# A change to a kernel

A Trainium2 kernel in Tile for eight cores. Each change is traced through the code before it is run; then its result is given, and at the end why.

## The inputs

From the reference program:

~~~python
kernel_name = 'mk_prb_d1_jaxref_r8_e9d5bd'
_drawn_inputs = setup_float32
def setup_float32(seed: int=0):
    np.random.seed(seed)
    _w = jnp.asarray
    def _L0_attn_setup():
        import jax, jax.numpy as jnp
        import numpy as np
        EMB, KDIM, B, S = (128, 64, 8, 256)
        key = jax.random.key(0)
        kx, kq, kk, kv1, kv2 = jax.random.split(key, 5)
        def xavier(k, shape):
            fan_in, fan_out = shape
            lim = (6.0 / (fan_in + fan_out)) ** 0.5
            return jax.random.uniform(k, shape, jnp.float32, -lim, lim)
        return {'x': jax.random.normal(kx, (B, S, EMB), jnp.float32), 'w_q': xavier(kq, (EMB, KDIM)), 'w_k': xavier(kk, (EMB, KDIM)), 'w_v1': xavier(kv1, (EMB, KDIM)), 'w_v2': xavier(kv2, (KDIM, EMB))}
    _L0_attn_in = _L0_attn_setup()
    def _L0_ffn_setup():
        import jax, jax.numpy as jnp
        import numpy as np
        E = 16
        H = 128
        F = 256
        TOP_K = 1
        B, S = (2, 128)
        key = jax.random.key(0)
        ks = jax.random.split(key, 7)
        s = 0.02
        return {'hidden_states': jax.random.normal(ks[0], (B, S, H), jnp.float32), 'w_router': jax.random.normal(ks[1], (E, H), jnp.float32) * s, 'gate_up_proj': jax.random.normal(ks[2], (E, H, 2 * F), jnp.float32) * s, 'down_proj': jax.random.normal(ks[3], (E, F, H), jnp.float32) * s, 'w_gate': jax.random.normal(ks[4], (F, H), jnp.float32) * s, 'w_up': jax.random.normal(ks[5], (F, H), jnp.float32) * s, 'w_down': jax.random.normal(ks[6], (H, F), jnp.float32) * s}
    _L0_ffn_in = _L0_ffn_setup()
    _d = {'L0_attn_x': _L0_attn_in['x'], 'L0_attn_w_q': _L0_attn_in['w_q'], 'L0_attn_w_k': _L0_attn_in['w_k'], 'L0_attn_w_v1': _L0_attn_in['w_v1'], 'L0_attn_w_v2': _L0_attn_in['w_v2'], 'L0_ffn_w_router': _L0_ffn_in['w_router'], 'L0_ffn_gate_up_proj': _L0_ffn_in['gate_up_proj'], 'L0_ffn_down_proj': _L0_ffn_in['down_proj'], 'L0_ffn_w_gate': _L0_ffn_in['w_gate'], 'L0_ffn_w_up': _L0_ffn_in['w_up'], 'L0_ffn_w_down': _L0_ffn_in['w_down']}
    _x0 = _d['L0_attn_x']
    _d['L0_attn_x'] = jax.random.normal(jax.random.fold_in(jax.random.key(0), 1), (4, 1024, 128), dtype=_x0.dtype)
    del _x0
    return _d
def setup_float32(seed=0):
    import zlib
    import numpy as np
    out = dict(_drawn_inputs(seed))
    spreads = {}
    factors = {'L0_ffn_w_router': 8.0,
     'L0_ffn_gate_up_proj': 8.0,
     'L0_ffn_down_proj': 8.0,
     'L0_ffn_w_gate': 6.961,
     'L0_ffn_w_up': 6.905,
     'L0_ffn_w_down': 6.879}
    for name, (base, spread) in spreads.items():
        noise = np.random.default_rng([zlib.crc32(name.encode()), seed]).standard_normal(out[name].shape)
        drawn = base * np.exp(spread * noise) if base else spread * noise
        out[name] = jnp.asarray(drawn.astype(out[name].dtype))
    for name, factor in factors.items():
        out[name] = (out[name] * factor).astype(out[name].dtype)
    return out
def setup_inputs():
    return {k: jnp.asarray(v).astype(jnp.bfloat16) for k, v in setup_float32(0).items()}
~~~

## The kernel

This version passes the check below.

~~~python
import concourse.bass as bass
import concourse.tile as tile
from concourse import mybir
from concourse.libnrt import (
    PhysicalAddress,
    get_dma_mask_from_physical,
    logical_to_physical_core_id,
)
F32 = mybir.dt.float32
BF = mybir.dt.bfloat16
I16 = mybir.dt.int16
I32 = mybir.dt.int32
ACT = mybir.ActivationFunctionType
OP = mybir.AluOpType
AX = mybir.AxisListType
NEG = -1.0e30
EPS = 1e-5
MAGIC = 12582912.0
def input_shard_spec():
    return {"L0_attn_x": (("core_a", "core_b"), None, None)}
def kernel(tc, ins, outs):
    nc = tc.nc
    x = ins["L0_attn_x"]
    out = outs[0]
    import contextlib
    with contextlib.ExitStack() as st:
        cst = st.enter_context(tc.sbuf_pool(name="cst", bufs=1))
        wk = st.enter_context(tc.sbuf_pool(name="wk", bufs=1))
        ps = st.enter_context(tc.psum_pool(name="ps", bufs=4))
        ps2 = st.enter_context(tc.psum_pool(name="ps2", bufs=2))
        st.enter_context(
            tc.manual_schedule(
                engines={
                    mybir.EngineType.PE, mybir.EngineType.Activation, mybir.EngineType.DVE,
                    mybir.EngineType.SP, mybir.EngineType.Pool,
                }
            )
        )
        uid = [0]
        def bank(dtype=F32, shape=(128, 512)):
            uid[0] += 1
            return ps.tile(list(shape), dtype, name=f"bk{uid[0]}", tag="bk")
        def warm(dst, n):
            for _ in range(n):
                nc.tensor.matmul(dst, ones[:], ones[:], start=True, stop=True)
        def pair(dtype=F32, w=512):
            uid[0] += 1
            return ps2.tile([128, 2, w], dtype, name=f"pr{uid[0]}", tag="pr")
        def sb(name, shape, dtype=BF):
            return wk.tile(list(shape), dtype, name=name)
        xa = sb("xa", [128, 4, 2, 128])
        nc.sync.dma_start(out=xa[:], in_=x[0].rearrange("(j p two) e -> p j two e", two=2, p=128))
        wr = sb("wr", [16, 128])
        nc.scalar.dma_start(out=wr[:], in_=ins["L0_ffn_w_router"][:, :])
        nc.scalar.preload_act_table_set("natural_log_exp_and_others")
        wqkv = sb("wqkv", [128, 3, 64])
        nc.sync.dma_start(out=wqkv[:, 0, :], in_=ins["L0_attn_w_q"][:, :])
        nc.sync.dma_start(out=wqkv[:, 1, :], in_=ins["L0_attn_w_k"][:, :])
        nc.sync.dma_start(out=wqkv[:, 2, :], in_=ins["L0_attn_w_v1"][:, :])
        wv2 = sb("wv2", [64, 128])
        nc.sync.dma_start(out=wv2[:], in_=ins["L0_attn_w_v2"][:, :])
        wsh = sb("wsh", [128, 6, 128])
        nc.sync.dma_start(
            out=wsh[:, 0:2, :], in_=ins["L0_ffn_w_gate"].rearrange("(p c) h -> p c h", c=2)
        )
        nc.sync.dma_start(
            out=wsh[:, 2:4, :], in_=ins["L0_ffn_w_up"].rearrange("(p c) h -> p c h", c=2)
        )
        wdn = sb("wdn", [128, 256])
        nc.sync.dma_start(out=wdn[:], in_=ins["L0_ffn_w_down"][:, :])
        W = sb("W", [128, 16, 768])
        nc.sync.dma_start(
            out=W[:, :, 0:512], in_=ins["L0_ffn_gate_up_proj"].rearrange("e h f -> h e f")
        )
        nc.sync.dma_start(
            out=W[:, :, 512:768].rearrange("p e (c h) -> p e c h", c=2),
            in_=ins["L0_ffn_down_proj"].rearrange("e (p c) h -> p e c h", c=2),
        )
        gat = [wk.tile([128, 4, 2, 128], BF, name=f"gat{j}") for j in range(4)]
        for j in range(4):
            nc.vector.memset(gat[j][:], 0.0)
        hv = nc.vector.partition_id() % 2
        ha = nc.scalar.partition_id() % 2
        hp = nc.gpsimd.partition_id() % 2
        def mk(name, shape, dtype, fill):
            t = cst.tile(list(shape), dtype, name=name)
            nc.gpsimd.memset(t[:], fill)
            return t
        ones = mk("ones", [128, 128], BF, 1.0)
        idb = cst.tile([128, 128], BF, name="idb")
        nc.gpsimd.affine_select(idb[:], ones[:], [[-1, 128]], OP.is_equal, 0.0, base=0, channel_multiplier=1)
        cen = cst.tile([128, 128], BF, name="cen")
        nc.gpsimd.memset(cen[:], -1.0 / 128)
        nc.gpsimd.affine_select(cen[:], cen[:], [[-1, 128]], OP.not_equal, 127.0 / 128, base=0, channel_multiplier=1)
        eps = mk("eps", [128, 1], F32, EPS)
        one1 = mk("one1", [128, 1], F32, 1.0)
        rst = mk("rst", [128, 4, 16], F32, 1.0)
        nc.gpsimd.memset(rst[:, :, 0:1], 0.0)
        lt = cst.tile([128, 128], BF, name="lt")
        nc.gpsimd.affine_select(lt[:], ones[:], [[1, 128]], OP.is_gt, 0.0, base=0, channel_multiplier=-1)
        base8 = cst.tile([128, 4, 16], BF, name="base8")
        nc.gpsimd.iota(base8[:], [[0, 4], [8, 16]], base=0, channel_multiplier=0, allow_small_or_imprecise_dtypes=True)
        npc = cst.tile([128, 1], F32, name="npc")
        nc.gpsimd.iota(npc[0:64, :], [[0, 1]], base=0, channel_multiplier=-1, allow_small_or_imprecise_dtypes=True)
        nc.gpsimd.iota(npc[64:128, :], [[0, 1]], base=-1024, channel_multiplier=-1, allow_small_or_imprecise_dtypes=True)
        zer = mk("zer", [128, 128], BF, 0.0)
        mm = cst.tile([128, 2, 128], BF, name="mm")
        nc.gpsimd.affine_select(mm[:, 0, :], zer[:], [[-1, 128]], OP.is_gt, NEG, base=0, channel_multiplier=1)
        nc.gpsimd.affine_select(mm[:, 1, :], zer[:], [[-1, 128]], OP.is_ge, NEG, base=0, channel_multiplier=1)
        mo = cst.tile([128, 128], BF, name="mo")
        nc.gpsimd.tensor_copy(mo[:], mm[:, bass.ds(hp, 1), :].rearrange("p o k -> p (o k)"))
        iot = cst.tile([128, 16, 64], I16, name="iot")
        nc.gpsimd.iota(iot[:], [[1024, 16], [1, 64]], base=0, channel_multiplier=0)
        vaug = cst.tile([128, 8, 129], BF, name="vaug")
        nc.gpsimd.memset(vaug[:, :, 128:129], 1.0)
        onesf = mk("onesf", [128, 128], F32, 1.0)
        idf = cst.tile([128, 128], F32, name="idf")
        nc.gpsimd.affine_select(idf[:], onesf[:], [[-1, 128]], OP.is_equal, 0.0, base=0, channel_multiplier=1)
        io2 = cst.tile([128, 896], I16, name="io2")
        nc.gpsimd.iota(io2[:], [[1, 896]], base=0, channel_multiplier=0)
        npo = cst.tile([128, 7], F32, name="npo")
        nc.gpsimd.iota(npo[:], [[-128, 7]], base=0, channel_multiplier=-1, allow_small_or_imprecise_dtypes=True)
        av = pair()
        wm = av[:, 1, 0:128]
        warm(wm, 15)
        t_wr = bank(BF, (128, 1024))
        nc.tensor.transpose(t_wr[:, 0:16], wr[:], idb[0:16, 0:16])
        xo = sb("xo", [128, 4, 128])
        xt = sb("xt", [128, 4, 128])
        nc.vector.tensor_copy(xo[:], xa[:, :, bass.ds(hv, 1), :].rearrange("p j o e -> p j (o e)"))
        nc.scalar.copy(xt[:], xa[:, :, bass.ds(1 - ha, 1), :].rearrange("p j o e -> p j (o e)"))
        srcs = (xo, xt)
        def two(name, shape, dtype=F32):
            return [sb(f"{name}{u}", shape, dtype) for u in range(2)]
        bs, dd, d2, m2, sv, var, lnv, rs, nmr = (
            two(n, [128, 4, 6] if n == "bs" else [128, 4])
            for n in ("bs", "dd", "d2", "m2", "sv", "var", "lnv", "rs", "nmr")
        )
        xs = two("xs", [128, 4, 128], BF)
        xn = xs[0]
        xnT = two("xnT", [128, 4, 128], BF)
        def bn(u, j):
            nc.vector.bn_stats(bs[u][:, j, :], srcs[u][:, j, :])
        def stat(u, k):
            b = bs[u]
            if k == 0:
                nc.vector.tensor_sub(dd[u][:], b[:, :, 1], b[:, :, 4])
                nc.vector.tensor_add(sv[u][:], b[:, :, 2], b[:, :, 5])
            elif k == 1:
                nc.vector.scalar_tensor_tensor(d2[u][:], dd[u][:], 0.25, dd[u][:], OP.mult, OP.mult)
            elif k == 2:
                nc.vector.scalar_tensor_tensor(var[u][:], sv[u][:], 1.0 / 128, d2[u][:], OP.mult, OP.add)
                nc.vector.tensor_add(m2[u][:], b[:, :, 1], b[:, :, 4])
            else:
                nc.vector.scalar_tensor_tensor(nmr[u][:], m2[u][:], -0.5, rs[u][:], OP.mult, OP.mult)
        def rsq(u):
            nc.scalar.activation(lnv[u][:], var[u][:], ACT.Ln, bias=eps[:])
            nc.scalar.activation(rs[u][:], lnv[u][:], ACT.Exp, scale=-0.5)
        def norm(eng, u, j):
            eng.tensor_scalar(
                xs[u][:, j, :], srcs[u][:, j, :], rs[u][:, j : j + 1], nmr[u][:, j : j + 1], OP.mult, OP.add
            )
        def transp(u):
            t_n = bank(BF, (128, 1024))
            for j in range(4):
                nc.tensor.transpose(t_n[:, j * 128 : (j + 1) * 128], xs[u][:, j, :], idb[:])
                if u == 0:
                    warm(wm, 4)
            nc.scalar.copy(xnT[u][:], t_n[:, 0:512].rearrange("p (a b) -> p a b", a=4))
        bn(0, 0)
        bn(0, 1)
        wr0 = sb("wr0", [128, 16])
        nc.vector.tensor_copy(wr0[:], t_wr[:, 0:16])
        t_x = bank(BF, (128, 1024))
        for j in range(4):
            nc.tensor.transpose(t_x[:, j * 128 : (j + 1) * 128], xo[:, j, :], idb[:])
        xrT = sb("xrT", [128, 512])
        nc.scalar.copy(xrT[:], t_x[:, 0:512])
        wcp = bank()
        nc.tensor.matmul(wcp[:, 0:16], cen[:], wr0[:], start=True, stop=True)
        wrT = sb("wrT", [128, 32])
        warm(wm, 2)
        bn(0, 2)
        bn(0, 3)
        nc.vector.tensor_copy(wrT[:, 0:16], wcp[:, 0:16])
        stat(0, 0)
        nc.vector.tensor_sub(wrT[:, 16:32], wcp[:, 0:16], wrT[:, 0:16])
        stat(0, 1)
        bn(1, 0)
        stat(0, 2)
        t_qkv = bank(BF, (128, 1024))
        for i in range(3):
            nc.tensor.transpose(t_qkv[0:64, i * 128 : (i + 1) * 128], wqkv[:, i, :], idb[:])
        wT = sb("wT", [64, 3, 128])
        nc.scalar.copy(wT[:], t_qkv[0:64, 0:384].rearrange("p (a b) -> p a b", a=3))
        rsq(0)
        for j in (1, 2, 3):
            bn(1, j)
        lg = bank()
        for j in range(4):
            for i in range(2):
                nc.tensor.matmul(
                    lg[:, j * 16 : j * 16 + 16], xrT[:, j * 128 : (j + 1) * 128], wrT[:, 16 * i : 16 * i + 16],
                    start=(i == 0), stop=(i == 1),
                )
        l = lg[:, 0:64].rearrange("p (j e) -> p j e", j=4)
        warm(wm, 2)
        nc.tensor.matmul(av[:, 0, 0:128], wT[:, 0, :], wT[:, 1, :], start=True, stop=True)
        nc.tensor.matmul(av[:, 0, 128:256], wT[:, 2, :], wv2[:], start=True, stop=True)
        A = sb("A", [128, 128])
        nc.scalar.mul(A[:], av[:, 0, 0:128], 0.125)
        t_s = pair(BF, 1024)
        for i in range(4):
            nc.tensor.transpose(t_s[:, 0, i * 128 : (i + 1) * 128], wsh[:, i, :], idb[:])
        wshT = sb("wshT", [128, 4, 128])
        nc.scalar.copy(wshT[:], t_s[:, 0, 0:512].rearrange("p (a b) -> p a b", a=4))
        av2 = bank()
        wm = av2[:, 0:128]
        warm(wm, 10)
        stat(1, 0)
        stat(0, 3)
        stat(1, 1)
        norm(nc.vector, 0, 0)
        stat(1, 2)
        rsq(1)
        for j in (1, 2, 3):
            norm(nc.vector, 0, j)
        xoT = xnT[0][:].rearrange("p a b -> p (a b)")
        mx = sb("mx", [128, 4], F32)
        oh0 = sb("oh0", [128, 4, 16], F32)
        cum = sb("cum", [128, 64], F32)
        oh = sb("oh", [128, 4, 16], BF)
        Wv = sb("Wv", [128, 128])
        nc.scalar.copy(Wv[:], av[:, 0, 128:256])
        sg = sb("sg", [128, 4], F32)
        sc = sb("sc", [128, 4], F32)
        nc.vector.reduce_max(mx[:], l, axis=AX.X)
        nc.vector.tensor_mul(sg[:], mx[:], rs[0][:])
        nc.scalar.activation(sg[:], sg[:], ACT.Exp, scale=-1.0)
        transp(0)
        wdv = wdn[:].rearrange("p (f c) -> p c f", c=2)
        for c in range(2):
            nc.tensor.transpose(t_s[:, 1, c * 128 : (c + 1) * 128], wdv[:, c, :], idb[:])
        wdT = sb("wdT", [128, 2, 128])
        nc.scalar.copy(wdT[:], t_s[:, 1, 0:256].rearrange("p (a b) -> p a b", a=2))
        warm(wm, 8)
        stat(1, 3)
        for j in (2, 3):
            norm(nc.gpsimd, 1, j)
        nc.vector.tensor_tensor(oh0[:], l, mx[:].unsqueeze(2).broadcast_to([128, 4, 16]), OP.is_ge)
        norm(nc.vector, 1, 0)
        nc.vector.tensor_tensor_scan(
            cum[:], rst[:].rearrange("p j e -> p (j e)"), oh0[:].rearrange("p j e -> p (j e)"), 0.0, OP.mult, OP.add
        )
        norm(nc.vector, 1, 1)
        nc.vector.tensor_scalar(sg[:], sg[:], 1.0, None, OP.add)
        ohf = oh[:].rearrange("p j e -> p (j e)")
        nc.vector.scalar_tensor_tensor(
            ohf, cum[:], 1.0, oh0[:].rearrange("p j e -> p (j e)"), OP.is_equal, OP.mult
        )
        nc.vector.reciprocal(sc[:], sg[:])
        qp = bank()
        nc.tensor.matmul(qp[:], A[:], xoT, start=True, stop=True)
        qA = sb("qA", [128, 512])
        nc.scalar.copy(qA[:], qp[:])
        rk = bank()
        b8f = base8[:].rearrange("p j e -> p (j e)")
        nc.tensor.matmul(rk[:, 0:64], ones[:], b8f, start=True, stop=False)
        nc.tensor.matmul(rk[:, 0:64], lt[:], ohf, start=False, stop=False)
        for s_ in (1, 2, 3):
            nc.tensor.matmul(rk[:, 16 * s_ : 64], ones[:], ohf[:, 0 : 64 - 16 * s_], start=False, stop=False)
        for j in range(4):
            nc.tensor.matmul(rk[:, 64:80], ones[:], ohf[:, 16 * j : 16 * j + 16], start=False, stop=(j == 3))
        transp(1)
        cmx = sb("cmx", [1, 1], I32)
        cnt = sb("cnt", [128, 16], F32)
        t4 = sb("t4", [128, 4, 16], F32)
        pos = sb("pos", [128, 4], F32)
        phl = sb("phl", [128, 2, 4])
        nc.vector.tensor_mul(t4[:], rk[:, 0:64].rearrange("p (j e) -> p j e", j=4), oh[:])
        nc.vector.reduce_sum(pos[:], t4[:], axis=AX.X)
        nc.scalar.copy(cnt[:], rk[:, 64:80])
        masks = (mm[:, 1, :], mo[:])
        nm = [sb(f"nm{j}", [128, 1], F32) for j in range(4)]
        Dm = [sb(f"Dm{j}", [128, 128]) for j in range(4)]
        P = [sb(f"P{j}", [128, 1024]) for j in range(4)]
        iof = iot[:].rearrange("p e s -> p (e s)")
        def mkP(eng, j):
            eng.tensor_scalar(P[j][:], iof, pos[:, j : j + 1], sc[:, j : j + 1], OP.is_equal, OP.mult)
        def values(u):
            vp = bank()
            for i in range(4):
                nc.tensor.matmul(vp[:, i * 128 : (i + 1) * 128], xnT[u][:, i, :], Wv[:], start=True, stop=True)
            nc.scalar.copy(vaug[:, 4 * u : 4 * u + 4, 0:128], vp[:].rearrange("p (a b) -> p a b", a=4))
        def stile(j):
            if j < 2:
                return bank()[:, 0 : 256 * (j + 1)].rearrange("p (u n) -> p u n", u=2)
            return pair()[:, :, 0 : 128 * (j + 1)]
        def score(j):
            n = 128 * (j + 1)
            sp = stile(j)
            one = j < 2
            for u in range(2):
                nc.tensor.matmul(
                    sp[:, u, 0:n], qA[:, j * 128 : (j + 1) * 128],
                    xnT[u][:, 0 : j + 1, :].rearrange("p a b -> p (a b)"),
                    start=(u == 0 or not one), stop=False,
                )
                nc.tensor.matmul(
                    sp[:, u, n - 128 : n], idb[:], masks[u], start=False, stop=(u == 1 or not one)
                )
            return sp
        def row_max(j, sp):
            nc.vector.reduce_max(nm[j][:], sp, axis=AX.XY, negate=True)
        def diag(j):
            nc.vector.tensor_scalar(Dm[j][:], idb[:], nm[j][:], None, OP.mult)
        PA = [sb(f"PA{j}", [128, 2, j + 1, 128]) for j in range(4)]
        def prob(j):
            n = 128 * (j + 1)
            sp = stile(j)
            one = j < 2
            for u in range(2):
                for i in range(j + 1):
                    nc.tensor.matmul(
                        sp[:, u, i * 128 : (i + 1) * 128], xnT[u][:, i, :], qA[:, j * 128 : (j + 1) * 128],
                        start=(i == 0 and (u == 0 or not one)), stop=False,
                    )
                nc.tensor.matmul(sp[:, u, j * 128 : n], masks[u], idb[:], start=False, stop=False)
            for u in range(2):
                nc.tensor.matmul(
                    sp[:, u, 0:n].rearrange("p (i q) -> p i q", q=128), ones[:],
                    Dm[j][:].unsqueeze(1).broadcast_to([128, j + 1, 128]),
                    start=False, stop=(u == 1 or not one),
                )
            nc.scalar.activation(PA[j][:].rearrange("p u i q -> p u (i q)"), sp, ACT.Exp)
        res = sb("res", [128, 4, 128], F32)
        ri = sb("ri", [128, 4], F32)
        def attend(j, op_):
            for i in range(j + 1):
                for u in range(2):
                    nc.tensor.matmul(
                        op_, PA[j][:, u, i, :], vaug[:, 4 * u + i, :],
                        start=(i == 0 and u == 0), stop=(i == j and u == 1),
                    )
        sh = sb("sh", [128, 2, 1, 512])
        def shared(c, b_):
            for q in range(2):
                nc.tensor.matmul(b_[q], wshT[:, 2 * q + c, :], xoT, start=True, stop=True)
            return b_
        sp0 = pair()
        sh0 = shared(0, [sp0[:, 0, :], sp0[:, 1, :]])
        nc.gpsimd.tensor_copy(phl[:, 0, :], pos[:])
        nc.gpsimd.tensor_sub(phl[:, 1, :], pos[:], phl[:, 0, :])
        mkP(nc.gpsimd, 3)
        mkP(nc.vector, 0)
        s0 = score(0)
        row_max(0, s0)
        nc.scalar.copy(sh[:, :, 0, :], sp0[:])
        nc.vector.reduce_max(cmx[:], rk[0:1, 64:80], axis=AX.X)
        diag(0)
        values(0)
        s1 = score(1)
        row_max(1, s1)
        values(1)
        s2 = score(2)
        s3 = score(3)
        HOT = [mybir.EngineType.PE, mybir.EngineType.Activation, mybir.EngineType.Pool]
        cv = nc.values_load(
            cmx[0:1, 0:1], engines=HOT, min_val=0, max_val=512,
            skip_runtime_bounds_check_because="a count of at most 512 tokens",
        )
        with tc.If(cv > 64, preferred_fallthrough_block=False):
            G = nc.gpsimd
            tA = sb("tA", [128, 16], F32)
            o128 = sb("o128", [128, 16], F32)
            exc = sb("exc", [128, 17], F32)
            ex2 = sb("ex2", [128, 16], F32)
            be = sb("be", [128, 16], F32)
            Do = sb("Do", [128, 16], F32)
            xof = sb("xof", [128, 4, 128], F32)
            G.tensor_copy(xof[:], xo[:])
            G.memset(exc[:], 0.0)
            G.tensor_scalar(tA[:], cnt[:], 1.0 / 128, -65.0 / 128 - 0.49609375, OP.mult, OP.add)
            G.tensor_scalar(tA[:], tA[:], 0.0, MAGIC, OP.max, OP.add)
            G.tensor_scalar(tA[:], tA[:], MAGIC - 1.0, None, OP.subtract)
            G.tensor_scalar(o128[:], cnt[:], 64.5, 128.0, OP.is_ge, OP.mult)
            G.tensor_mul(o128[:], o128[:], tA[:])
            a, b = o128, ex2
            for d in (1, 2, 4, 8):
                G.tensor_copy(b[:, 0:d], a[:, 0:d])
                G.tensor_add(b[:, d:16], a[:, d:16], a[:, 0 : 16 - d])
                a, b = b, a
            G.tensor_copy(exc[:, 1:17], a[:])
            G.tensor_scalar(be[:], base8[:, 0, :], 128.0, None, OP.mult)
            G.tensor_sub(Do[:], exc[:, 0:16], be[:])
            t5 = sb("t5", [128, 4, 16], F32)
            t6 = sb("t6", [128, 4, 8], F32)
            sD = sb("sD", [128, 4], F32)
            sE = sb("sE", [128, 4], F32)
            po = sb("po", [128, 4], F32)
            mpo = sb("mpo", [128, 4], F32)
            msc = sb("msc", [128, 4], F32)
            def sum16(dst, src):
                G.tensor_add(t6[:], src[:, :, 0:8], src[:, :, 8:16])
                G.tensor_add(t6[:, :, 0:4], t6[:, :, 0:4], t6[:, :, 4:8])
                G.tensor_add(t6[:, :, 0:2], t6[:, :, 0:2], t6[:, :, 2:4])
                G.tensor_add(dst.unsqueeze(2), t6[:, :, 0:1], t6[:, :, 1:2])
            G.tensor_mul(t5[:], oh[:], be[:].unsqueeze(1).broadcast_to([128, 4, 16]))
            sum16(sE[:], t5)
            G.tensor_sub(sE[:], pos[:], sE[:])
            G.tensor_scalar(sE[:], sE[:], 63.5, None, OP.is_ge)
            G.tensor_mul(t5[:], oh[:], Do[:].unsqueeze(1).broadcast_to([128, 4, 16]))
            sum16(sD[:], t5)
            G.tensor_add(po[:], pos[:], sD[:])
            G.tensor_scalar(po[:], po[:], 63.0, None, OP.subtract)
            G.tensor_mul(po[:], po[:], sE[:])
            G.tensor_scalar(po[:], po[:], 1.0, None, OP.subtract)
            G.tensor_scalar(mpo[:], po[:], -1.0, None, OP.mult)
            so_ = sb("so_", [128, 4], F32)
            G.tensor_mul(so_[:], mx[:], rs[0][:])
            nc.scalar.activation(so_[:], so_[:], ACT.Exp, scale=-1.0)
            nc.scalar.activation(so_[:], so_[:], ACT.Ln, bias=one1[:])
            nc.scalar.activation(so_[:], so_[:], ACT.Exp, scale=-1.0)
            G.tensor_scalar(msc[:], so_[:], -1.0, None, OP.mult)
            lt16 = sb("lt16", [1, 7, 16], F32)
            eki = sb("eki", [1, 8], I32)
            for k in range(7):
                G.tensor_scalar(lt16[:, k, :], exc[0:1, 1:17], 128.0 * k, None, OP.is_le)
            for d in (8, 4, 2, 1):
                G.tensor_add(lt16[:, :, 0:d], lt16[:, :, 0:d], lt16[:, :, d : 2 * d])
            G.tensor_scalar(eki[:, 0:7].unsqueeze(2), lt16[:, :, 0:1], 15.0, None, OP.min)
            G.tensor_copy(eki[:, 7:8], exc[0:1, 16:17])
            pr = bank()
            for j in range(4):
                nc.tensor.matmul(
                    pr[:, j * 128 : (j + 1) * 128], po[:, j : j + 1].broadcast_to([128, 128]), idf[:],
                    start=True, stop=True,
                )
            pro = sb("pro", [128, 512], F32)
            nc.scalar.copy(pro[:], pr[:])
            def blocks(k0, k1):
                n = k1 - k0
                ab = sb(f"ab{k0}", [128, 896])
                Po = [sb(f"Po{k0}{j}", [128, 128 * n]) for j in range(4)]
                for j in range(4):
                    nc.scalar.activation(
                        ab[:, 0 : 128 * n], io2[:, 128 * k0 : 128 * k1], ACT.Abs, bias=mpo[:, j : j + 1]
                    )
                    nc.scalar.activation(
                        Po[j][:], ab[:, 0 : 128 * n], ACT.Relu, bias=so_[:, j : j + 1], scale=msc[:, j : j + 1]
                    )
                PTo = sb(f"PTo{k0}", [128, n, 512])
                for k in range(n):
                    nc.scalar.activation(ab[:, 0:512], pro[:], ACT.Abs, bias=npo[:, k0 + k : k0 + k + 1])
                    nc.scalar.activation(PTo[:, k, :], ab[:, 0:512], ACT.Relu, bias=one1[:], scale=-1.0)
                xgo = sb(f"xgo{k0}", [128, 128 * n])
                for lo in range(0, 128 * n, 512):
                    hi = min(lo + 512, 128 * n)
                    gp = bank()
                    for j in range(4):
                        nc.tensor.matmul(
                            gp[:, 0 : hi - lo], xn[:, j, :], Po[j][:, lo:hi], start=(j == 0), stop=(j == 3)
                        )
                    nc.scalar.copy(xgo[:, lo:hi], gp[:, 0 : hi - lo])
                yo = sb(f"yo{k0}", [128, n, 128])
                ho = sb(f"ho{k0}", [128, n, 2, 128])
                so = sb(f"so{k0}", [128, n, 2, 128], F32)
                uo = sb(f"uo{k0}", [128, n, 2, 128], F32)
                for k in range(n):
                    rv = nc.tensor.value_load(eki[0:1, k0 + k : k0 + k + 1], min_val=0, max_val=15)
                    we = W[:, bass.ds(rv, 1), :].rearrange("p o f -> p (o f)")
                    gu = bank()
                    for c in range(2):
                        for q in range(2):
                            nc.tensor.matmul(
                                gu[:, (2 * q + c) * 128 : (2 * q + c + 1) * 128],
                                we[:, 256 * q + c : 256 * q + 256 : 2],
                                xgo[:, 128 * k : 128 * k + 128], start=True, stop=True,
                            )
                    gu4 = gu[:].rearrange("p (q c s) -> p q c s", q=2, c=2)
                    nc.scalar.activation(so[:, k], gu4[:, 0], ACT.Silu)
                    nc.scalar.copy(uo[:, k], gu4[:, 1])
                    G.tensor_mul(ho[:, k], so[:, k], uo[:, k])
                    yk = bank()
                    for c in range(2):
                        nc.tensor.matmul(
                            yk[:, 0:128], ho[:, k, c, :], we[:, 512 + 128 * c : 640 + 128 * c],
                            start=(c == 0), stop=(c == 1),
                        )
                    nc.scalar.copy(yo[:, k, :], yk[:, 0:128])
                ad = sb(f"ad{k0}", [128, 4, 128], F32)
                for j in range(4):
                    ao = bank()
                    for k in range(n):
                        nc.tensor.matmul(
                            ao[:, 0:128], PTo[:, k, j * 128 : (j + 1) * 128], yo[:, k, :],
                            start=(k == 0), stop=(k == n - 1),
                        )
                    nc.scalar.copy(ad[:, j, :], ao[:, 0:128])
                G.tensor_add(xof[:], xof[:], ad[:])
                G.tensor_copy(xo[:], xof[:])
            nc.scalar.preload_act_table_set("silu_and_others")
            blocks(0, 2)
            nb = nc.values_load(eki[0:1, 7:8], engines=HOT, min_val=0, max_val=896)
            with tc.If(nb > 256):
                blocks(2, 7)
            nc.scalar.preload_act_table_set("natural_log_exp_and_others")
        prob(0)
        pr = bank()
        for j in range(4):
            for q in range(2):
                nc.tensor.matmul(
                    pr[:, j * 128 : (j + 1) * 128], phl[:, q, j : j + 1].broadcast_to([128, 128]), idb[:],
                    start=(q == 0), stop=(q == 1),
                )
        prs = sb("prs", [128, 512], I16)
        nc.scalar.activation(prs[:], pr[:], ACT.Identity, bias=npc[:])
        diag(1)
        row_max(2, s2)
        prob(1)
        diag(2)
        row_max(3, s3)
        Pq = sb("Pq", [128, 2, 512])
        rsum = sb("rsum", [128, 1], F32)
        nc.scalar.activation(Pq[:], s3, ACT.Exp, bias=nm[3][:], accum_out=rsum[:])
        prob(2)
        mkP(nc.vector, 1)
        mkP(nc.vector, 2)
        ri3 = sb("ri3", [128, 1], F32)
        D3 = sb("D3", [128, 128])
        nc.vector.reciprocal(ri3[:], rsum[:])
        nc.vector.tensor_scalar(D3[:], idb[:], ri3[:], None, OP.mult)
        nc.scalar.preload_act_table_set("silu_and_others")
        PT = sb("PT", [128, 8, 512])
        for g in (3, 4, 5, 6, 7):
            nc.gpsimd.tensor_scalar(PT[:, g, :], prs[:], 2048.0 * g, None, OP.is_equal)
        xg = sb("xg", [128, 1024])
        for g in range(3):
            nc.vector.tensor_scalar(PT[:, g, :], prs[:], 2048.0 * g, None, OP.is_equal)
        def gather(h_):
            g_ = bank()
            for j in range(4):
                nc.tensor.matmul(
                    g_[:], xn[:, j, :], P[j][:, 512 * h_ : 512 * h_ + 512], start=(j == 0), stop=(j == 3)
                )
            nc.vector.tensor_copy(xg[:, 512 * h_ : 512 * h_ + 512], g_[:])
        gather(0)
        gather(1)
        hsh = sb("hsh", [128, 2, 512])
        hA = sb("hA", [128, 2, 2, 512])
        sst = sb("sst", [128, 2, 512])
        def gate_up(h_, c, gu):
            for q in range(2):
                for e in range(8 * h_, 8 * h_ + 8):
                    nc.tensor.matmul(
                        gu[q][:, 64 * (e % 8) : 64 * (e % 8) + 64], W[:, e, 256 * q + c : 256 * q + 256 : 2],
                        xg[:, 64 * e : 64 * e + 64], start=True, stop=True,
                    )
            tmp = sb(f"ast{h_}{c}", [128, 512])
            nc.scalar.activation(tmp[:], gu[0], ACT.Silu)
            return tmp, gu[1]
        def glu(h_, c, t):
            nc.vector.tensor_mul(hA[:, c, h_, :], t[0][:], t[1])
        def in_pair():
            t = pair()
            return [t[:, 0, :], t[:, 1, :]]
        nc.scalar.activation(sst[:, 0, :], sh[:, 0, 0, :], ACT.Silu)
        g00 = gate_up(0, 0, in_pair())
        xb = bank()
        for j in range(3):
            attend(j, xb[:, 129 * j : 129 * j + 129])
        nc.vector.reciprocal(
            ri[:, 0:3].unsqueeze(2), xb[:, 0:387].rearrange("p (j w) -> p j w", w=129)[:, :, 128:129]
        )
        for j in range(3):
            nc.vector.tensor_scalar(res[:, j, :], xb[:, 129 * j : 129 * j + 128], ri[:, j : j + 1], None, OP.mult)
        nc.vector.tensor_mul(hsh[:, 0, :], sst[:, 0, :], sh[:, 1, 0, :])
        glu(0, 0, g00)
        glu(0, 1, gate_up(0, 1, [bank()[:], bank()[:]]))
        t3 = in_pair()
        for u in range(2):
            for i in range(4):
                nc.tensor.matmul(
                    t3[u][:, i * 128 : (i + 1) * 128], Pq[:, u, i * 128 : (i + 1) * 128], D3[:],
                    start=True, stop=True,
                )
        nc.scalar.copy(PA[3][:, 0].rearrange("p i q -> p (i q)"), t3[0])
        glu(1, 0, gate_up(1, 0, [bank()[:], bank()[:]]))
        glu(1, 1, gate_up(1, 1, in_pair()))
        nc.scalar.copy(PA[3][:, 1].rearrange("p i q -> p (i q)"), t3[1])
        sh1 = shared(1, [bank()[:], bank()[:]])
        nc.scalar.activation(sst[:, 1, :], sh1[0], ACT.Silu)
        nc.vector.tensor_mul(hsh[:, 1, :], sst[:, 1, :], sh1[1])
        fin = [sb(f"fin{j}", [128, 128]) for j in range(4)]
        y = []
        def expert_down(g0, g1, copy):
            ya = bank()
            yt = sb(f"y{g0}", [128, g1 - g0, 128])
            for g in range(g0, g1):
                for c in range(2):
                    for i in range(2):
                        e = 2 * g + i
                        nc.tensor.matmul(
                            ya[64 * i : 64 * i + 64, (g - g0) * 128 : (g - g0 + 1) * 128],
                            hA[:, c, e // 8, 64 * (e % 8) : 64 * (e % 8) + 64],
                            W[:, e, 512 + 128 * c : 640 + 128 * c],
                            start=(c == 0), stop=(c == 1),
                        )
            copy(yt[:], ya[:, 0 : 128 * (g1 - g0)].rearrange("p (a b) -> p a b", b=128))
            y.extend(yt[:, i, :] for i in range(g1 - g0))
        expert_down(0, 4, nc.scalar.copy)
        ap0 = in_pair()
        acc = [ap0[0][:, 0:128], ap0[1][:, 0:128]]
        def base(j):
            nc.tensor.matmul(acc[j], idb[:], xo[:, j, :], start=True, stop=False)
            nc.tensor.matmul(acc[j], hsh[:, 0, j * 128 : (j + 1) * 128], wdT[:, 0, :], start=False, stop=False)
        def base1(j):
            nc.tensor.matmul(acc[j], hsh[:, 1, j * 128 : (j + 1) * 128], wdT[:, 1, :], start=False, stop=False)
        def combine(j, lo, hi):
            for g in range(lo, hi):
                nc.tensor.matmul(acc[j], PT[:, g, j * 128 : (j + 1) * 128], y[g], start=False, stop=(g == 7))
        base(0)
        base(1)
        expert_down(4, 6, nc.scalar.copy)
        expert_down(6, 8, nc.vector.tensor_copy)
        ap1 = in_pair()
        acc.extend([ap1[0][:, 0:128], ap1[1][:, 0:128]])
        base(2)
        base(3)
        for j in range(4):
            combine(j, 0, 4)
        for i in range(4):
            for u in range(2):
                nc.tensor.matmul(acc[3], PA[3][:, u, i, :], vaug[:, 4 * u + i, 0:128], start=False, stop=False)
        for j in range(4):
            base1(j)
        for j in range(4):
            combine(j, 4, 8)
        for j in range(4):
            if j < 3:
                nc.vector.tensor_add(fin[j][:], acc[j], res[:, j, :])
            else:
                nc.vector.tensor_copy(fin[j][:], acc[j])
        with tc.collective(replica_groups=[list(range(8))], shared_outs=[g_[:] for g_ in gat], sems=4) as cc:
            recv = cc.sems
            for arm in tc.SwitchCoreId([mybir.EngineType.Pool]):
                lg_ = arm.logical
                rank = lg_ % 8
                base = lg_ - rank
                n4 = arm.node_id_4
                pt = logical_to_physical_core_id(base, n4, trn_type="TRN2")
                def mask_to0(r):
                    src = logical_to_physical_core_id(base + r, n4, trn_type="TRN2")
                    return get_dma_mask_from_physical(src, pt)
                tgt = PhysicalAddress.from_phys(pt)
                m = mask_to0(rank)
                for j in range(4):
                    cc.remote_dma(
                        gat[j][:, rank // 2, rank % 2, :], fin[j][:],
                        remote_sem=recv[j], pid=tgt.pnc, routing_id=tgt.rid, dma_engine_mask=m,
                    )
                if rank == 0:
                    tot = sum(bin(mask_to0(r)).count("1") for r in range(8))
                    for j in range(4):
                        cc.wait_inc(recv[j], tot, acquire=[gat[j][:]])
        ov = out.rearrange("b (j p two) e -> p b j (two e)", two=2, p=128)
        for j in range(4):
            (nc.sync if j % 2 == 0 else nc.scalar).dma_start(
                out=ov[:, :, j], in_=gat[j][:].rearrange("p b t e -> p b (t e)")
            )
~~~

## The check

Each version is built for the chip and then run in the instruction-level simulator with its race detector on. The run must end, and the outputs must be finite and agree with the reference within bounds. A version can fail by a data race, a semaphore race, a deadlock, NaN or inf, wrong values, a read of memory that it has not written, or a refusal by the build. The simulator fills memory that was never written with NaN and refuses most reads of bytes that still belong to an earlier tile. Tile gives a tile its slot at its first write; tiles of one tag take their slots in the order in which the code first writes them, while other ready work may be reordered; a deadlock over slots is found when the kernel is built.

## Change 1, to the kernel above

~~~diff
--- before.py
+++ after.py
@@ -111,8 +111,7 @@
         nc.gpsimd.tensor_copy(mo[:], mm[:, bass.ds(hp, 1), :].rearrange("p o k -> p (o k)"))
         iot = cst.tile([128, 16, 64], I16, name="iot")
         nc.gpsimd.iota(iot[:], [[1024, 16], [1, 64]], base=0, channel_multiplier=0)
-        vaug = cst.tile([128, 8, 129], BF, name="vaug")
-        nc.gpsimd.memset(vaug[:, :, 128:129], 1.0)
+        vv = cst.tile([128, 8, 128], BF, name="vv")
         onesf = mk("onesf", [128, 128], F32, 1.0)
         idf = cst.tile([128, 128], F32, name="idf")
         nc.gpsimd.affine_select(idf[:], onesf[:], [[-1, 128]], OP.is_equal, 0.0, base=0, channel_multiplier=1)
@@ -282,7 +281,11 @@
         nc.scalar.copy(cnt[:], rk[:, 64:80])
         masks = (mm[:, 1, :], mo[:])
         nm = [sb(f"nm{j}", [128, 1], F32) for j in range(4)]
-        Dm = [sb(f"Dm{j}", [128, 128]) for j in range(4)]
+        rsum = [sb(f"rsum{j}", [128, 1], F32) for j in range(4)]
+        ri = [sb(f"ri{j}", [128, 1], F32) for j in range(4)]
+        Dr = [sb(f"Dr{j}", [128, 128]) for j in range(4)]
+        Pq = [sb(f"Pq{j}", [128, 2, 128 * (j + 1)]) for j in range(4)]
+        PA = [sb(f"PA{j}", [128, 2, 128 * (j + 1)]) for j in range(4)]
         P = [sb(f"P{j}", [128, 1024]) for j in range(4)]
         iof = iot[:].rearrange("p e s -> p (e s)")
         def mkP(eng, j):
@@ -291,15 +294,16 @@
             vp = bank()
             for i in range(4):
                 nc.tensor.matmul(vp[:, i * 128 : (i + 1) * 128], xnT[u][:, i, :], Wv[:], start=True, stop=True)
-            nc.scalar.copy(vaug[:, 4 * u : 4 * u + 4, 0:128], vp[:].rearrange("p (a b) -> p a b", a=4))
-        def stile(j):
-            if j < 2:
-                return bank()[:, 0 : 256 * (j + 1)].rearrange("p (u n) -> p u n", u=2)
-            return pair()[:, :, 0 : 128 * (j + 1)]
+            return vp
+        def values_out(u, vp):
+            nc.scalar.copy(vv[:, 4 * u : 4 * u + 4, :], vp[:].rearrange("p (a b) -> p a b", a=4))
+        def in_pair():
+            t = pair()
+            return [t[:, 0, :], t[:, 1, :]]
         def score(j):
             n = 128 * (j + 1)
-            sp = stile(j)
             one = j < 2
+            sp = bank()[:, 0 : 2 * n].rearrange("p (u n) -> p u n", u=2) if one else pair()[:, :, 0:n]
             for u in range(2):
                 nc.tensor.matmul(
                     sp[:, u, 0:n], qA[:, j * 128 : (j + 1) * 128],
@@ -312,58 +316,48 @@
             return sp
         def row_max(j, sp):
             nc.vector.reduce_max(nm[j][:], sp, axis=AX.XY, negate=True)
-        def diag(j):
-            nc.vector.tensor_scalar(Dm[j][:], idb[:], nm[j][:], None, OP.mult)
-        PA = [sb(f"PA{j}", [128, 2, j + 1, 128]) for j in range(4)]
-        def prob(j):
-            n = 128 * (j + 1)
-            sp = stile(j)
-            one = j < 2
+        def prob(j, sp):
+            nc.scalar.activation(Pq[j][:], sp, ACT.Exp, bias=nm[j][:], accum_out=rsum[j][:])
+        def inv(j):
+            nc.vector.reciprocal(ri[j][:], rsum[j][:])
+            nc.vector.tensor_scalar(Dr[j][:], idb[:], ri[j][:], None, OP.mult)
+        def turn(j, dst):
             for u in range(2):
                 for i in range(j + 1):
                     nc.tensor.matmul(
-                        sp[:, u, i * 128 : (i + 1) * 128], xnT[u][:, i, :], qA[:, j * 128 : (j + 1) * 128],
-                        start=(i == 0 and (u == 0 or not one)), stop=False,
+                        dst[:, u, i * 128 : (i + 1) * 128], Pq[j][:, u, i * 128 : (i + 1) * 128], Dr[j][:],
+                        start=True, stop=True,
                     )
-                nc.tensor.matmul(sp[:, u, j * 128 : n], masks[u], idb[:], start=False, stop=False)
-            for u in range(2):
-                nc.tensor.matmul(
-                    sp[:, u, 0:n].rearrange("p (i q) -> p i q", q=128), ones[:],
-                    Dm[j][:].unsqueeze(1).broadcast_to([128, j + 1, 128]),
-                    start=False, stop=(u == 1 or not one),
-                )
-            nc.scalar.activation(PA[j][:].rearrange("p u i q -> p u (i q)"), sp, ACT.Exp)
-        res = sb("res", [128, 4, 128], F32)
-        ri = sb("ri", [128, 4], F32)
-        def attend(j, op_):
+        def attend(j):
             for i in range(j + 1):
                 for u in range(2):
                     nc.tensor.matmul(
-                        op_, PA[j][:, u, i, :], vaug[:, 4 * u + i, :],
-                        start=(i == 0 and u == 0), stop=(i == j and u == 1),
+                        acc[j], PA[j][:, u, i * 128 : (i + 1) * 128], vv[:, 4 * u + i, :], start=False, stop=False
                     )
-        sh = sb("sh", [128, 2, 1, 512])
         def shared(c, b_):
             for q in range(2):
                 nc.tensor.matmul(b_[q], wshT[:, 2 * q + c, :], xoT, start=True, stop=True)
-            return b_
-        sp0 = pair()
-        sh0 = shared(0, [sp0[:, 0, :], sp0[:, 1, :]])
         nc.gpsimd.tensor_copy(phl[:, 0, :], pos[:])
         nc.gpsimd.tensor_sub(phl[:, 1, :], pos[:], phl[:, 0, :])
         mkP(nc.gpsimd, 3)
         mkP(nc.vector, 0)
         s0 = score(0)
         row_max(0, s0)
-        nc.scalar.copy(sh[:, :, 0, :], sp0[:])
+        prob(0, s0)
         nc.vector.reduce_max(cmx[:], rk[0:1, 64:80], axis=AX.X)
-        diag(0)
-        values(0)
         s1 = score(1)
         row_max(1, s1)
-        values(1)
+        vp = values(0)
+        values_out(0, vp)
+        prob(1, s1)
+        mkP(nc.vector, 1)
+        vp = values(1)
+        values_out(1, vp)
         s2 = score(2)
+        row_max(2, s2)
+        prob(2, s2)
         s3 = score(3)
+        row_max(3, s3)
         HOT = [mybir.EngineType.PE, mybir.EngineType.Activation, mybir.EngineType.Pool]
         cv = nc.values_load(
             cmx[0:1, 0:1], engines=HOT, min_val=0, max_val=512,
@@ -505,7 +499,6 @@
             with tc.If(nb > 256):
                 blocks(2, 7)
             nc.scalar.preload_act_table_set("natural_log_exp_and_others")
-        prob(0)
         pr = bank()
         for j in range(4):
             for q in range(2):
@@ -514,37 +507,27 @@
                     start=(q == 0), stop=(q == 1),
                 )
         prs = sb("prs", [128, 512], I16)
-        nc.scalar.activation(prs[:], pr[:], ACT.Identity, bias=npc[:])
-        diag(1)
-        row_max(2, s2)
-        prob(1)
-        diag(2)
-        row_max(3, s3)
-        Pq = sb("Pq", [128, 2, 512])
-        rsum = sb("rsum", [128, 1], F32)
-        nc.scalar.activation(Pq[:], s3, ACT.Exp, bias=nm[3][:], accum_out=rsum[:])
-        prob(2)
-        mkP(nc.vector, 1)
+        prob(3, s3)
+        nc.scalar.preload_act_table_set("silu_and_others")
         mkP(nc.vector, 2)
-        ri3 = sb("ri3", [128, 1], F32)
-        D3 = sb("D3", [128, 128])
-        nc.vector.reciprocal(ri3[:], rsum[:])
-        nc.vector.tensor_scalar(D3[:], idb[:], ri3[:], None, OP.mult)
-        nc.scalar.preload_act_table_set("silu_and_others")
+        nc.vector.tensor_scalar(prs[:], pr[:], npc[:], None, OP.add)
+        for j in range(3):
+            inv(j)
+        sh0 = [bank()[:], bank()[:]]
+        shared(0, sh0)
+        xg = sb("xg", [128, 1024])
+        def gather(h_):
+            g_ = bank()
+            for k, j in enumerate((0, 1, 3, 2)):
+                nc.tensor.matmul(
+                    g_[:], xn[:, j, :], P[j][:, 512 * h_ : 512 * h_ + 512], start=(k == 0), stop=(k == 3)
+                )
+            nc.vector.tensor_copy(xg[:, 512 * h_ : 512 * h_ + 512], g_[:])
+        gather(0)
+        inv(3)
         PT = sb("PT", [128, 8, 512])
         for g in (3, 4, 5, 6, 7):
             nc.gpsimd.tensor_scalar(PT[:, g, :], prs[:], 2048.0 * g, None, OP.is_equal)
-        xg = sb("xg", [128, 1024])
-        for g in range(3):
-            nc.vector.tensor_scalar(PT[:, g, :], prs[:], 2048.0 * g, None, OP.is_equal)
-        def gather(h_):
-            g_ = bank()
-            for j in range(4):
-                nc.tensor.matmul(
-                    g_[:], xn[:, j, :], P[j][:, 512 * h_ : 512 * h_ + 512], start=(j == 0), stop=(j == 3)
-                )
-            nc.vector.tensor_copy(xg[:, 512 * h_ : 512 * h_ + 512], g_[:])
-        gather(0)
         gather(1)
         hsh = sb("hsh", [128, 2, 512])
         hA = sb("hA", [128, 2, 2, 512])
@@ -561,41 +544,32 @@
             return tmp, gu[1]
         def glu(h_, c, t):
             nc.vector.tensor_mul(hA[:, c, h_, :], t[0][:], t[1])
-        def in_pair():
-            t = pair()
-            return [t[:, 0, :], t[:, 1, :]]
-        nc.scalar.activation(sst[:, 0, :], sh[:, 0, 0, :], ACT.Silu)
+        def shared_glu(c, t):
+            nc.scalar.activation(sst[:, c, :], t[0], ACT.Silu)
+            nc.vector.tensor_mul(hsh[:, c, :], sst[:, c, :], t[1])
+        shared_glu(0, sh0)
         g00 = gate_up(0, 0, in_pair())
-        xb = bank()
-        for j in range(3):
-            attend(j, xb[:, 129 * j : 129 * j + 129])
-        nc.vector.reciprocal(
-            ri[:, 0:3].unsqueeze(2), xb[:, 0:387].rearrange("p (j w) -> p j w", w=129)[:, :, 128:129]
-        )
-        for j in range(3):
-            nc.vector.tensor_scalar(res[:, j, :], xb[:, 129 * j : 129 * j + 128], ri[:, j : j + 1], None, OP.mult)
-        nc.vector.tensor_mul(hsh[:, 0, :], sst[:, 0, :], sh[:, 1, 0, :])
+        g01 = gate_up(0, 1, in_pair())
+        t0 = bank()[:, 0:256].rearrange("p (u n) -> p u n", u=2)
+        t1 = bank()[:].rearrange("p (u n) -> p u n", u=2)
+        turn(0, t0)
+        g10 = gate_up(1, 0, [bank()[:], bank()[:]])
+        nc.scalar.copy(PA[0][:], t0)
         glu(0, 0, g00)
-        glu(0, 1, gate_up(0, 1, [bank()[:], bank()[:]]))
-        t3 = in_pair()
-        for u in range(2):
-            for i in range(4):
-                nc.tensor.matmul(
-                    t3[u][:, i * 128 : (i + 1) * 128], Pq[:, u, i * 128 : (i + 1) * 128], D3[:],
-                    start=True, stop=True,
-                )
-        nc.scalar.copy(PA[3][:, 0].rearrange("p i q -> p (i q)"), t3[0])
-        glu(1, 0, gate_up(1, 0, [bank()[:], bank()[:]]))
-        glu(1, 1, gate_up(1, 1, in_pair()))
-        nc.scalar.copy(PA[3][:, 1].rearrange("p i q -> p (i q)"), t3[1])
-        sh1 = shared(1, [bank()[:], bank()[:]])
-        nc.scalar.activation(sst[:, 1, :], sh1[0], ACT.Silu)
-        nc.vector.tensor_mul(hsh[:, 1, :], sst[:, 1, :], sh1[1])
+        glu(0, 1, g01)
+        turn(1, t1)
+        for g in range(3):
+            nc.vector.tensor_scalar(PT[:, g, :], prs[:], 2048.0 * g, None, OP.is_equal)
+        g11 = gate_up(1, 1, in_pair())
+        nc.scalar.copy(PA[1][:], t1)
+        glu(1, 0, g10)
+        glu(1, 1, g11)
+        sh1 = in_pair()
+        shared(1, sh1)
+        shared_glu(1, sh1)
         fin = [sb(f"fin{j}", [128, 128]) for j in range(4)]
-        y = []
-        def expert_down(g0, g1, copy):
-            ya = bank()
-            yt = sb(f"y{g0}", [128, g1 - g0, 128])
+        y = sb("y", [128, 8, 128])
+        def expert_down(g0, g1, ya):
             for g in range(g0, g1):
                 for c in range(2):
                     for i in range(2):
@@ -606,41 +580,52 @@
                             W[:, e, 512 + 128 * c : 640 + 128 * c],
                             start=(c == 0), stop=(c == 1),
                         )
-            copy(yt[:], ya[:, 0 : 128 * (g1 - g0)].rearrange("p (a b) -> p a b", b=128))
-            y.extend(yt[:, i, :] for i in range(g1 - g0))
-        expert_down(0, 4, nc.scalar.copy)
-        ap0 = in_pair()
-        acc = [ap0[0][:, 0:128], ap0[1][:, 0:128]]
-        def base(j):
-            nc.tensor.matmul(acc[j], idb[:], xo[:, j, :], start=True, stop=False)
-            nc.tensor.matmul(acc[j], hsh[:, 0, j * 128 : (j + 1) * 128], wdT[:, 0, :], start=False, stop=False)
-        def base1(j):
-            nc.tensor.matmul(acc[j], hsh[:, 1, j * 128 : (j + 1) * 128], wdT[:, 1, :], start=False, stop=False)
+        acc = []
+        def base(j, c):
+            nc.tensor.matmul(
+                acc[j], hsh[:, c, j * 128 : (j + 1) * 128], wdT[:, c, :], start=(c == 0), stop=False
+            )
         def combine(j, lo, hi):
             for g in range(lo, hi):
-                nc.tensor.matmul(acc[j], PT[:, g, j * 128 : (j + 1) * 128], y[g], start=False, stop=(g == 7))
-        base(0)
-        base(1)
-        expert_down(4, 6, nc.scalar.copy)
-        expert_down(6, 8, nc.vector.tensor_copy)
-        ap1 = in_pair()
-        acc.extend([ap1[0][:, 0:128], ap1[1][:, 0:128]])
-        base(2)
-        base(3)
+                nc.tensor.matmul(
+                    acc[j], PT[:, g, j * 128 : (j + 1) * 128], y[:, g, :], start=False, stop=(g == 7)
+                )
+        acc.append(bank()[:, 0:128])
+        acc.append(bank()[:, 0:128])
+        base(0, 0)
+        attend(0)
+        ya = bank()
+        expert_down(0, 4, ya)
+        nc.scalar.copy(y[:, 0:4, :], ya[:].rearrange("p (a b) -> p a b", b=128))
+        base(1, 0)
+        attend(1)
+        t2 = pair()[:, :, 0:384]
+        turn(2, t2)
+        nc.scalar.copy(PA[2][:], t2)
+        yb = bank()
+        expert_down(4, 8, yb)
+        nc.vector.tensor_copy(y[:, 4:8, :], yb[:].rearrange("p (a b) -> p a b", b=128))
+        t3 = pair()
+        turn(3, t3)
+        nc.scalar.copy(PA[3][:], t3[:])
+        combine(0, 0, 4)
+        combine(1, 0, 4)
+        base(0, 1)
+        base(1, 1)
+        ap_ = in_pair()
+        acc.extend([ap_[0][:, 0:128], ap_[1][:, 0:128]])
+        for j in (2, 3):
+            base(j, 0)
+            base(j, 1)
+            combine(j, 0, 4)
+        combine(0, 4, 8)
+        combine(1, 4, 8)
+        attend(2)
+        attend(3)
+        combine(2, 4, 8)
+        combine(3, 4, 8)
         for j in range(4):
-            combine(j, 0, 4)
-        for i in range(4):
-            for u in range(2):
-                nc.tensor.matmul(acc[3], PA[3][:, u, i, :], vaug[:, 4 * u + i, 0:128], start=False, stop=False)
-        for j in range(4):
-            base1(j)
-        for j in range(4):
-            combine(j, 4, 8)
-        for j in range(4):
-            if j < 3:
-                nc.vector.tensor_add(fin[j][:], acc[j], res[:, j, :])
-            else:
-                nc.vector.tensor_copy(fin[j][:], acc[j])
+            nc.vector.tensor_add(fin[j][:], acc[j], xo[:, j, :])
         with tc.collective(replica_groups=[list(range(8))], shared_outs=[g_[:] for g_ in gat], sems=4) as cc:
             recv = cc.sems
             for arm in tc.SwitchCoreId([mybir.EngineType.Pool]):
~~~

### Trace

1. The hunks, in order.
 - Constants: `vaug` [128,8,129] and its ones-column memset become `vv` [128,8,128].
 - Tiles: `Dm` goes. `rsum`, `ri`, `Dr` and `Pq` become lists of four, and `PA[j]` is [128,2,128(j+1)].
 - `values` returns `vp`; `values_out` copies it. `in_pair` moves up and `stile` is inlined.
 - `prob` becomes an Exp of the score tile with `bias=nm[j]`. `inv`, `turn` and a new `attend` into `acc[j]` are added.
 - Before the If: `sp0`/`sh` go, and prob 0 to 2, row_max 2 and 3 and mkP 1 arrive.
 - After the If: `prs` moves to VectorE, `shared(0)` takes two banks, and the gather order is 0,1,3,2.
 - GLU section: g00 and g01 use pairs, `t0`/`t1` use banks, g10 uses banks, g11 and `sh1` use pairs.
 - Tail: `y` is one tile, `acc[0..1]` are banks, `acc[2..3]` are one pair, and the residual is added from `xo`.

2. `vv`. Does any reader see a column nobody wrote? `values_out(0)` writes indices 0..3 and `values_out(1)` writes 4..7, each 128 wide. `attend` reads `vv[:, 4 * u + i, :]`, 0..7 at most. No printed use of `vaug` remains. The denominator formerly taken from column 128 now comes from `rsum`. Closed.

3. Score tiles. s0 is `bank()[:, 0 : 2 * n]` with n=128, viewed as [128,2,128]; s1 has n=256 and fills one bank. In those, u=0 starts the group, clearing the bank's bits. The u=1 matmul has start=False and overwrites clear columns, and its mask matmul then adds. For j=2,3 each u has its own bank and its own start. Every column that Exp reads is written: 128, 256, 384 and 512 per u.

4. `prob`. Shapes: `Pq[j]` is [128,2,128(j+1)], the same as `sp`. `rsum[j]` is [128,1] fp32. `nm[j]` is the negated row maximum over both u, so exponents are at most 0. Masked entries become exp(-1e30)=0. In u=0 the diagonal is kept by `is_ge`, so every sum is at least about 1 and the reciprocal is finite. s2 and s3 span two banks in one read; the Trainium skill's advanced-details page allows one instruction to read several PSUM banks.

5. Activation sets. prob 0..2 run under `natural_log_exp_and_others`. The If switches to silu and reloads the exp set at its end. `prob(3, s3)` then precedes `preload_act_table_set("silu_and_others")`. After that only Silu and copies occur. Closed.

6. Does anything before the If cycle over bank slots (4)? PE order: s0, s1, vp0, vp1, s2, s3. `rk` is released after `cmx`, t_n after the `xnT[1]` copy, s0 after `prob(0)`. vp0 needs one free slot beside rk, s0, s1, and t_n's is free. vp1 can take rk's or s0's. DVE order is mkP0, row_max0, cmx, row_max1, mkP1, row_max2, row_max3; each row_max needs only a score already ahead on PE. ScalarE order is prob0, vp0 copy, prob1, vp1 copy, prob2; no entry needs a later PE instruction. Pairs: s2 and s3 take the slots of `av` and `t_s`, whose last readers (`Wv`, `wdT`) come earlier.

7. The If. s3 stays live across it in a pair slot; the body uses only `bank()`, and every earlier bank tile but `av2`, which only warm-up matmuls write, has its last reader ahead of the If on ScalarE or DVE. The names `pos`, `oh`, `xo`, `rs`, `mx`, `cnt` still exist. `xo` may be rewritten there by `G.tensor_copy(xo[:], xof[:])`. Formerly PE read it; now DVE does, an engine absent from HOT. Can that read be early? It goes through the tile `xo[:]`, so the dependency on the Pool write is tracked, and the DVE add also waits for `acc`, whose PE instructions follow the If. No raw semaphore is involved.

8. `prs` on VectorE: `tensor_scalar(prs[:], pr[:], npc[:], None, OP.add)`. One PSUM tensor input, an fp32 pointer scalar, int16 output in SBUF: legal. Values: pos is 1024e plus rank, at most 15360+511=15871; `npc` goes down to -1024-63. All fit int16 and are integers in fp32. The hi/lo split in `phl` keeps pos exact. `npc` is fully written by its two iotas.

9. Slots after the If, banks. pr, sh0a, sh0b, gather0 make four. gather1 can take pr's, which DVE frees with `prs` ahead of the gather0 copy. `t0` takes a gather slot. g10 needs two more: sh0a/sh0b go after `shared_glu(0)`, and gather1's goes after its copy. DVE does those before anything that needs g10. `t1` takes the fourth beside t0 and g10's two. `acc[0]` can take the slot of g10's gate bank, which ScalarE frees with g10's Silu, right before t0's copy to `PA[0]`. `ya` can take t0's slot, released by the `PA[0]` copy, and `acc[1]` that of t1 or of g10's up bank, released by the `PA[1]` copy and `glu(1, 0)`. `yb` is the fourth beside acc0, acc1, ya. No fifth simultaneous tile.

10. Pairs. g00 and g01 take s2's and s3's slots. g11 needs g00 freed by `glu(0, 0)`, and sh1 needs g01 freed by `glu(0, 1)`; on DVE both precede `glu(1, ...)`. t2 follows g11, t3 follows sh1, `ap_` follows t2 after the `PA[2]` copy. ScalarE order near the end: y0 copy, PA2 copy, PA3 copy, each with its PE producer ahead of `base(2,0)`. Closed, no cycle.

11. `turn`. out[k,q] = sum over r of Pq[r,k]·Dr[r,q] = Pq[q,k]·ri[q]. j=0: i=0, u=0,1, all 256 columns of t0. j=2: blocks 0,1,2 per u, 384 columns. j=3: 512 per bank. The copies to `PA` match these extents. `attend` then sums PA[k,q]·vv[k,e], the normalised attention, block i of u against index 4u+i. Rounding 1/sum to bf16 costs under half a percent, the same form that `D3` had for j=3.

12. Accumulation groups in `acc`. Each acc sits alone in a bank, so its start clears nobody. acc0: `base(0,0)` start, attend, combine 0..3, `base(0,1)`, combine 4..7 with stop at g=7. acc1 is the same. acc2 and acc3: both bases, combine 0..3, attend, combine 4..7. Each term appears once; the identity matmul of `xo` is replaced by the final add for all four j.

13. Gather: order (0,1,3,2) with start at k=0 and stop at k=3; `xn` and `P` are indexed by the same j. P[1] and P[2] are made on DVE ahead of the gather copies and P[3] on Pool. `expert_down(4, 8)` writes columns 0..511 of yb from hA half 1, filled by `glu(1,0)` and `glu(1,1)`. Its two i halves lie in different quadrants, so their starts do not clear each other. PT 0..2 come from DVE and 3..7 from Pool, before combine.

14. Operands of the last adds: `acc[j]` in PSUM, `xo[:, j, :]` in SBUF, bf16 output; one PSUM input. `glu` and `shared_glu` likewise take one PSUM tensor. `fin` is written before the collective, whose lines are unchanged. `base` is rebound only after its last call.

15. Weighing: no fault followed. The riskiest access is DVE's read of `xo` after an If in which Pool may rewrite it; the tracked tile access and the wait for `acc[j]` close it. Next is bank occupancy in the tail, closed by the counts in steps 9 and 10. The forecast is a pass.

Verdict before the run: it passes the check (chance of passing: 87 in 100).

### Result

The version passed the check.

## Why change 1 passed

A near version deadlocked:

~~~text
concourse.bass_interp.DeadlockException: Deadlock detected!
Tile bk30_690 (needed by I-664, BassTileConditionalBlock from kernel.py::507) is waiting for a slot of tag 'bk' of pool 'ps' (bufs=4); only 1 of that tag's slots is held (by bk20_554), but this control-flow block can't start until as many are free as its body uses.
If the tiles on a line above must be live at the same time, raise bufs= for their tag or give some of them another tag.
Core 0, ins I-842, InstLoadActFuncSet from kernel.py::509 deadlocked waiting for instruction I-664, BassTileConditionalBlock from kernel.py::507 to start in instruction I-842
[cut]
~~~

From that version to this one:

~~~diff
--- before.py
+++ after.py
@@ -359,12 +359,4 @@
         s3 = score(3)
         row_max(3, s3)
-        pr = bank()
-        for j in range(4):
-            for q in range(2):
-                nc.tensor.matmul(
-                    pr[:, j * 128 : (j + 1) * 128], phl[:, q, j : j + 1].broadcast_to([128, 128]), idb[:],
-                    start=(q == 0), stop=(q == 1),
-                )
-        prs = sb("prs", [128, 512], I16)
         HOT = [mybir.EngineType.PE, mybir.EngineType.Activation, mybir.EngineType.Pool]
         cv = nc.values_load(
@@ -508,4 +500,12 @@
                 blocks(2, 7)
             nc.scalar.preload_act_table_set("natural_log_exp_and_others")
+        pr = bank()
+        for j in range(4):
+            for q in range(2):
+                nc.tensor.matmul(
+                    pr[:, j * 128 : (j + 1) * 128], phl[:, q, j : j + 1].broadcast_to([128, 128]), idb[:],
+                    start=(q == 0), stop=(q == 1),
+                )
+        prs = sb("prs", [128, 512], I16)
         prob(3, s3)
         nc.scalar.preload_act_table_set("silu_and_others")
~~~

The easiest place to break is the name `pr`, which stands for two tiles. The If body has its own `pr = bank()`, and a Python `with` block opens no scope.

Here the second `pr = bank()`, its matmuls and its reader `nc.vector.tensor_scalar(prs[:], pr[:], npc[:], None, OP.add)` all follow the If. The reader gets the tile just filled, and no `bk` tile is live across a conditional.

The near version moved allocation and matmuls before the If and left the reader after it. The body rebinds `pr`, so the later read holds the body's tile. Counting `uid` from `av` as 1, the outer tile is number 19, the body's `bk20`, and the first `gp` of `blocks(2, 7)` is `bk30`. These match the message: `bk20_554` is held while `bk30_690` waits. The block named is thus the inner `tc.If(nb > 256)`, and I-842 is the `preload_act_table_set` two lines below it, as the message's lines 507 and 509 also show.

The deciding rule comes from the message: a control-flow block whose body needs all the slots of a tag can't start while a tile that the body does not use holds one of them. The read that would free `bk20` comes after that block. The deadlock was found while building, so nothing reached a chip. With more slots the read would still have taken the wrong tile (not run).

The trace in hindsight. The forecast was right. Step 7 comes nearest: it finds every earlier `bank()` tile done with before the If, so all four slots can be free. Step 9 then places `pr` after the If.

The recount confirms 15871 and -1024-63 in step 8 and the four simultaneous banks in step 9. 

The gap is that no step asks which tile the name `pr` denotes after a body that assigns `pr`, nor whether the inner If finds its slots free. Step 15 calls the `xo` read, raised in step 7, the riskiest access, while the near run shows that a `bk` tile held across a conditional whose body needs all the slots of that tag is what breaks. The result settles the doubt about slots. It bears on Pool's rewrite of `xo` only if the run entered the If body, which nothing printed shows.

To carry over. When a tile's allocation or its reader moves across a Tile If, check that the body does not assign the same Python name, and that no tile of the tag is held across the outer or a nested If whose body needs all its slots.
